# A change to a kernel

A Trainium2 kernel in Tile. Each change is traced through the code before it is run; then its result is given, and at the end why.

## The inputs

The reference program's inputs, by name, type and shape:

~~~text
x: float32 [32, 512, 256]
adj: float32 [512, 512]
L0_gnn_W1: float32 [512, 256]
L0_gnn_b1: float32 [256]
L0_gnn_W2: float32 [256, 1]
L0_gnn_b2: float32 [1]
L0_gnn_Wa: float32 [256, 256]
L0_gnn_ba: float32 [256]
L0_gnn_Wm: float32 [256, 256]
L0_gnn_bm: float32 [256]
L0_gnn_beta1: float32 []
L0_gnn_beta2: float32 []
L0_gnn_beta3: float32 []
L1_gnn_W: float32 [256, 256]
L1_gnn_b: float32 [256]
L2_gnn_W1: float32 [256, 256]
L2_gnn_W2: float32 [256]
L2_gnn_b2: float32 [1]
L2_gnn_bias2: float32 [256]
L3_gnn_W1: float32 [512, 256]
L3_gnn_b1: float32 [256]
L3_gnn_W2: float32 [256, 1]
L3_gnn_b2: float32 [1]
L3_gnn_Wa: float32 [256, 256]
L3_gnn_ba: float32 [256]
L3_gnn_Wm: float32 [256, 256]
L3_gnn_bm: float32 [256]
L3_gnn_beta1: float32 []
L3_gnn_beta2: float32 []
L3_gnn_beta3: float32 []
~~~

## The kernel

This version passes the check below. Parts that the changes do not touch are left out, as marked.

~~~python
from contextlib import ExitStack
import concourse.bass as bass
import concourse.tile as tile
from concourse import mybir
from concourse.masks import make_identity
from concourse._compat import with_exitstack
F32 = mybir.dt.float32
BF16 = mybir.dt.bfloat16
I32 = mybir.dt.int32
AF = mybir.ActivationFunctionType
ALU = mybir.AluOpType
AX = mybir.AxisListType
PSUM = bass.MemoryType.PSUM
P = 128
N = 512
D = 256
NC = N // P
DC = D // P
G = 32
NB = 4
HALF = NC // 2 * P
OWN = 8
PANELS = 2
LINES = PANELS * P
LEAD = 3
LEAD_AT_ENDS = 5
TAIL = 6
CELLS = HALF * N
ITEMS = NC * OWN + 2 * PANELS
SPARE = NC // 2 * OWN * P + LINES
GROUP = NB * D
HELD = 8
def mm(nc, out, pairs):
    for n, (lhsT, rhs) in enumerate(pairs):
        nc.tensor.matmul(out, lhsT, rhs, start=(n == 0), stop=(n == len(pairs) - 1))
class Model:
    def __init__(self, ctx, tc, a):
        nc = self.nc = tc.nc
        self.tc, self.a = tc, a
        const = self.const = ctx.enter_context(tc.tile_pool(name="const", bufs=1))
        self.ident = const.tile([P, P], F32, name="ident")
        make_identity(nc, self.ident)
        self.adj = const.tile([P, NC, N], F32, name="adj")
        for c in range(NC):
            nc.sync.dma_start(self.adj[:, c, :], a["adj"][c * P : (c + 1) * P, :])
        self.g0, self.g3 = self.gnn_first("L0_gnn"), self.gnn_first("L3_gnn")
    def rest(self, temp, psum):
        at = 0
        def raw(shape):
            nonlocal at
            n = shape[-1] * (shape[1] if len(shape) == 3 else 1)
            t = temp[:, at : at + n]
            at += n
            return t.rearrange("p (c d) -> p c d", c=shape[1]) if len(shape) == 3 else t
# ... lines 55 to 61 left out
    def bcast(self, name, n, pool=None):
        t = (pool or self.const).tile([P, n], F32, name=f"bc_{name}")
        self.nc.scalar.dma_start(t, self.a[name].partition_broadcast(P))
        return t
    def load(self, name, shape, view, pool=None):
        t = (pool or self.const).tile(shape, F32, name=f"w_{name}")
        self.nc.scalar.dma_start(t, view)
        return t
    def column(self, name):
        t = self.const.tile([P, DC, 1], F32, name=f"col_{name}")
        self.nc.sync.dma_start(t, self.a[name].rearrange("(c p o) -> p c o", p=P, o=1))
        return t
    def gnn_first(self, L):
# ... lines 75 to 78 left out
        w["W2bc"] = const.tile([P, D], F32, name=f"{L}_W2bc")
        nc.scalar.dma_start(w["W2bc"], a[f"{L}_W2"].rearrange("k o -> (k o)").partition_broadcast(P))
        w["b2"] = self.bcast(f"{L}_b2", 1)
        w["nb2"] = const.tile([P, 1], F32, name=f"{L}_nb2")
        w["bcol"] = const.tile([P, DC, 1], F32, name=f"{L}_bcol")
        if L == "L3_gnn":
            w["bbc"] = const.tile([P, D], F32, name=f"{L}_bbc")
        for key in ("Wa", "Wm"):
            w[key] = const.tile([P, DC, D], F32, name=f"{L}_{key}")
# ... lines 88 to 101 left out
    def gnn_scaled(self, w, beta, biases):
        nc = self.nc
        for key, n in (("Wa", 2), ("Wm", 3)):
            nc.vector.tensor_scalar(w[key], w[key], beta[n], None, ALU.mult)
            col, bc = biases[key]
            if n == 2:
                nc.vector.tensor_scalar(w["bcol"], col, beta[n], None, ALU.mult)
                nc.vector.tensor_scalar(w["bbc"], bc, beta[n], None, ALU.mult)
            else:
                nc.vector.scalar_tensor_tensor(w["bcol"], col, beta[n], w["bcol"], ALU.mult, ALU.add)
                nc.vector.scalar_tensor_tensor(w["bbc"], bc, beta[n], w["bbc"], ALU.mult, ALU.add)
    def others_loads(self, raw):
        nc, a, const = self.nc, self.a, self.const
        self.b_1 = self.column("L1_gnn_b")
        self.w2 = self.column("L2_gnn_W2")
        self.b2 = self.bcast("L2_gnn_b2", 1)
        self.bias2 = self.column("L2_gnn_bias2")
        self.W1_1, self.W1_2 = raw([P, DC, D]), raw([P, DC, D])
        nc.scalar.dma_start(self.W1_1, a["L1_gnn_W"].rearrange("(c p) d -> p c d", p=P))
        nc.scalar.dma_start(self.W1_2, a["L2_gnn_W1"].rearrange("(c p) i -> p c i", p=P))
        self.twob2 = const.tile([P, 1], F32, name="twob2")
        self.WT_1 = const.tile([P, DC, D], F32, name="WT_1")
        self.WT_2 = const.tile([P, DC, D + 1], F32, name="WT_2")
# ... lines 125 to 139 left out
    def adj_turned(self, c, psum):
        pt = psum()
        for r in range(NC):
            self.nc.tensor.transpose(pt[:, r * P : (r + 1) * P], self.adj[:, r, c * P : (c + 1) * P], self.ident)
        return pt
class Counts:
    def __init__(self, ctx, m):
        nc, tc, const = m.nc, m.tc, m.const
        self.lines = const.tile([P, NC], F32, name="lines")
        self.diag = const.tile([P, NC], F32, name="diag")
        self.excess = const.tile([1, 1], I32, name="excess")
        with tc.tile_pool(name="c_sb", bufs=2) as sb, tc.tile_pool(name="c_ps", bufs=1, space=PSUM) as ps:
            ones = sb.tile([P, N], F32, name="c_ones", bufs=1)
            nc.vector.memset(ones, 1.0)
            count = sb.tile([P, NC], F32, name="count", bufs=1)
            there = sb.tile([P, NC], F32, name="c_there", bufs=1)
            for c in range(NC):
                cs, at = slice(c * P, (c + 1) * P), slice(c, c + 1)
                mask = sb.tile([P, N], F32, name="mask")
                nc.vector.scalar_tensor_tensor(
                    mask, m.adj[:, c, :], 0.0, ones, ALU.not_equal, ALU.mult, accum_out=count[:, at]
                )
                junk = sb.tile([P, P], F32, name="djunk")
                nc.vector.scalar_tensor_tensor(
                    junk, m.adj[:, c, cs], 1.0, m.ident, ALU.mult, ALU.mult, accum_out=self.diag[:, at]
                )
            nc.vector.tensor_scalar(there, self.diag, 0.0, None, ALU.not_equal)
            nc.vector.tensor_tensor(count, count, there, ALU.subtract)
            nc.vector.tensor_scalar(self.lines, count, float(-OWN), 0.0, ALU.add, ALU.max)
            pc = ps.tile([1, NC], F32, name="pc")
            nc.tensor.matmul(pc, ones[:, 0:1], self.lines, start=True, stop=True)
            half = sb.tile([1, 2], F32, name="half")
            nc.vector.tensor_reduce(half, pc.rearrange("p (h c) -> p h c", h=2), AX.X, ALU.add)
            most = sb.tile([1, 1], F32, name="most")
            nc.vector.tensor_reduce(most, half, AX.X, ALU.max)
            nc.vector.tensor_scalar(self.excess, most, float(-LINES), None, ALU.add)
def item_of(c, k):
    return c * OWN + k
def panel_of(half, q):
    return NC * OWN + half * PANELS + q
class Edges:
    def __init__(self, m, pool):
        nc = self.nc = m.nc
        self.m = m
        self.iu = pool.tile([P, 2 * PANELS], I32, name="iu")
        self.iv, self.cell = (pool.tile([P, ITEMS], I32, name=n) for n in ("iv", "cell"))
        self.value = pool.tile([P, ITEMS], F32, name="value")
        self.inode = pool.tile([P, 2 * PANELS], I32, name="inode")
        order = [item_of(0, j) for j in range(OWN // 2)]
        for lead, other in ((0, 2), (2, 1), (1, 3)):
            for j in range(OWN // 2):
                order += [item_of(lead, OWN // 2 + j), item_of(other, j)]
        tail = [panel_of(h, q) for h in range(2) for q in range(PANELS)]
        for j in range(OWN // 2):
            order.append(item_of(3, OWN // 2 + j))
            order += tail[j : j + 1]
        self.order = order
    def value_of(self, j):
        k = self.order.index(j)
        return self.value[:, k : k + 1]
    def half_of(self, j):
        return j // OWN // 2 if j < NC * OWN else (j - NC * OWN) // PANELS
    def build(self, counts, adjT, lists, psum, big, tmp):
        nc, m = self.nc, self.m
        n_small = 1024
        def sheet(n):
            nonlocal n_small
            t = fl[:, n_small : n_small + n]
            n_small += n
            return t
# ... lines 210 to 214 left out
        before = fl[:, 0:P]
# ... lines 216 to 229 left out
        spare = sheet(NC * OWN)
# ... lines 231 to 233 left out
        rows = []
        for _ in range(2):
            rows.append(big(F32, 2048).rearrange("p (c a v) -> p c a v", c=2, a=2))
        rows = [rows[c // 2][:, c % 2] for c in range(NC)]
        pb = psum()[:, 0:NC]
        base, end = sheet(NC), sheet(NC)
# ... lines 240 to 265 left out
        for c in (0, 2, 1, 3):
            if c == 1:
# ... lines 268 to 286 left out
                two = tmp.tile([P, 2, 2 * N], F32, name="got", tag="eT")
                for k in range(2 * PANELS):
                    if k < 2:
                        gots.append(two[:, k, :])
                    else:
                        gots.append(tmp.tile([P, 2 * N], F32, name=f"got{k}", tag=("h1", "hT1")[k - 2]))
# ... lines 293 to 331 left out
        yield
    def slots(self, js, v, there, t, start, spare, off=None):
        nc = self.nc
        at = js if off is None else slice(off, off + js.stop - js.start)
        v, there, t, spare = v[:, at], there[:, at], t[:, at], spare[:, at]
# ... lines 337 to 341 left out
        else:
            nc.vector.tensor_tensor(t, v, start, ALU.add)
            nc.vector.tensor_tensor(t, t, spare, ALU.subtract)
        nc.vector.tensor_tensor(t, t, there, ALU.mult)
        nc.vector.tensor_tensor(self.cell[:, js], t, spare, ALU.add)
class Group:
    def __init__(self, sp, w, name):
        self.w = w
        self.table = sp.dram.tile([2 * N, GROUP], F32, name=f"table_{name}")
        self.cells = sp.cells[name[0]]
        self.s = sp.grp.tile([P, ITEMS, NB], F32, name=f"s{name[0]}")
        self.self_s = sp.grp.tile([P, NC, NB], F32, name=f"self_s{name[0]}")
def by_two(t, n=2):
    return t.rearrange("p (c d) -> p c d", c=n)
class Sparse:
    def __init__(self, ctx, m, counts, xr, outr, B):
        self.m, self.nc, self.tc, self.counts = m, m.nc, m.tc, counts
        tc = m.tc
        self.xr, self.outr = xr, outr
        pool = lambda n, b, **k: ctx.enter_context(tc.tile_pool(name=n, bufs=b, **k))
        self.dram = pool("dram", 1, space=bass.MemoryType.DRAM)
        self.cells = {
            k: [self.dram.tile([CELLS + SPARE, NB], F32, name=f"cells_{k}{q}") for q in range(2)] for k in "03"
        }
        self.lists = self.dram.tile([N, 2 * N], F32, name="lists")
        self.x2s = self.dram.tile([B, P, NC, D], F32, name="x2s")
        self.xT, self.x2T = (self.dram.tile([B, P, DC, N], F32, name=n) for n in ("xT", "x2T"))
        self.e = Edges(m, pool("edges", 1))
        self.adjT = pool("adjT1", 1).tile([P, NC, N], F32, name="adjT")
        self.grp = pool("grp", 2)
        self.act, self.small, self.gath = pool("act", 1), pool("small", 2), pool("gath", 5)
        self.ps = pool("ps", 7, space=PSUM)
        self.ps_f1 = pool("ps_f1", 1, space=PSUM)
        self.later, self.bigs, self.given, self.marks = None, 0, None, {}
    def psum(self):
        return self.ps.tile([P, N], F32, name="pst", tag="pst")
    def weave(self, streams):
        order = []
        for k, (_, times, _) in enumerate(streams):
            order += [(at, k, j) for j, at in enumerate(times)]
        due, running = [], set()
        def run(k, j):
            g, times = streams[k][:2]
            room = next(g, None)
            if j == len(times) - 1:
                for _ in g:
                    raise AssertionError("more pieces than told")
            return room
        def fill(upto):
            while len(due) > upto:
                run(*due.pop(0))
        for _, k, j in sorted(order):
            kind, end = streams[k][2], len(streams[k][1]) - 1
            if kind == "fill":
                due.append((k, j))
                fill(HELD if running else 0)
                continue
            if kind == "main" and j == 0:
                running.add(k)
            elif j == 0 and kind != "free":
                fill(0)
            room = run(k, j)
            if kind == "main":
                self.mark()
            if room and due:
                fill(len(due) - (1 if len(due) < HELD // 2 else 2))
            if kind == "main" and j == end:
                running.remove(k)
        fill(0)
    def last_of(self, engine):
        for i in reversed(self.nc.cur_bb.bb.instructions):
            if i.engine == engine:
                return i.name
    def mark(self):
        for engine, names in self.marks.items():
            names.append(self.last_of(engine))
    def behind(self, ins):
        names = self.marks.setdefault(ins.ins.engine, [])
        if len(names) > 1 and names[-2]:
            order = mybir.DependencyInfo(mybir.DependencyClass.NoSync, mybir.DependencyReason.DATA)
            self.tc.add_manual_dep(ins.ins, names[-2], order, reason="behind the middle stage")
    def big(self, dtype, n, layer=None):
        self.bigs += 1
        if layer is None:
            layer = 3 if self.bigs <= NC else 0
        return self.act.tile([P, n], dtype, name="big", tag=f"SA{layer}", bufs=NC)
    def setup(self):
        for w in (self.m.g0, self.m.g3):
            self.nc.vector.tensor_scalar(w["nb2"], w["b2"], -1.0, None, ALU.mult)
        self.zero = self.act.tile([P, GROUP], F32, name="zero", tag="hWa3")
        self.nc.gpsimd.memset(self.zero, 0.0)
        edges = self.built = self.e.build(self.counts, self.adjT, self.lists, self.psum, self.big, self.act)
        for _ in range(NC):
            next(edges)
            yield
        self.rest = self.m.rest(self.big(F32, 2048), self.psum)
        next(self.rest)
        self.zeros(self.cells["0"])
        yield
        for _ in range(NC + 2 * (OWN // 2 + 1)):
            next(edges)
            yield
    def zeros_behind(self):
        self.behind(self.nc.vector.memset(self.zero, 0.0))
        self.zeros(self.cells["3"])
        yield
    def zeros(self, cells):
        for c in cells:
            flat = c[0:CELLS, :].rearrange("(q p a) b -> q p (a b)", q=4, p=P)
            for q in range(4):
                self.nc.gpsimd.dma_start(flat[q], self.zero)
    def setup_behind(self):
        yield from self.built
    def setup_rest(self):
        yield from self.rest
    def turned(self, h, name, tag=None):
        nc = self.nc
        hT = self.act.tile([P, DC, N], F32, name=name, tag=tag or name)
        for c in range(DC):
            pt = self.psum()
            for r in range(NC):
                nc.tensor.transpose(pt[:, r * P : (r + 1) * P], h[:, r, c * P : (c + 1) * P], self.m.ident)
            nc.scalar.copy(hT[:, c, :], pt)
        return hT
    def pre(self, g, b, hT):
        nc, w = self.nc, g.w
        rows = g.table.rearrange("(c p k) (b d) -> p c k b d", p=P, k=2, b=NB)
        for c in range(NC):
            cs = slice(c * P, (c + 1) * P)
            if c % 2 == 0:
                two = [self.psum() for _ in range(2)]
                for k, pp in enumerate(two):
                    ks = slice((c + k) * P, (c + k + 1) * P)
                    nc.tensor.matmul(pp, hT[:, 0, ks], w["W1"][:, 0::DC, :], start=True, stop=False)
            pp = two[c % 2]
            nc.tensor.matmul(pp, hT[:, 1, cs], w["W1"][:, 1::DC, :], start=False, stop=True)
            puv = self.small.tile([P, 2, D], F32, name="puv", bufs=3)
            nc.vector.tensor_tensor(puv[:, 0, :], pp[:, 0:D], w["b1bc"], ALU.add)
            nc.scalar.copy(puv[:, 1, :], pp[:, D:])
            both = self.small.tile([P, D], F32, name="both", bufs=1)
            nc.vector.tensor_tensor(both, pp[:, D:], puv[:, 0, :], ALU.add)
            nc.vector.scalar_tensor_tensor(
                both, both, 0.0, w["W2bc"], ALU.max, ALU.mult, accum_out=g.self_s[:, c, b : b + 1]
            )
            self.settle()
            self.later = lambda c=c, puv=puv: nc.sync.dma_start(rows[:, c, :, b, :], puv)
            yield
    def settle(self):
        if self.later:
            self.later()
        self.later = None
    def exp_of(self, w, t):
        self.behind(self.nc.scalar.activation(t, t, AF.Exp, bias=w["nb2"], scale=-1.0))
    def sigmoid_of(self, t):
        self.behind(self.nc.vector.tensor_scalar(t, t, 1.0, None, ALU.add))
        self.nc.vector.reciprocal(t, t)
    def put(self, g, half, at, s):
        self.nc.gpsimd.indirect_dma_start(
            out=g.cells[half], out_offset=bass.IndirectOffsetOnAxis(ap=at, axis=0), in_=s, in_offset=None
        )
    def fetch(self, rows, g, at):
        self.nc.gpsimd.indirect_dma_start(
            out=rows, out_offset=None, in_=g.table, in_offset=bass.IndirectOffsetOnAxis(ap=at, axis=0)
        )
    def edges(self, g, spare=()):
        nc, e, w = self.nc, self.e, g.w
        flat = "p c b -> p (c b)"
        own = g.self_s.rearrange(flat)
        ready, fetched = [], {}
        lead = LEAD_AT_ENDS if spare else LEAD
        tags = [None] * 5 + list(spare)
        mine = {}
        places = g.table.rearrange("(c p k) n -> c k p n", p=P, k=2)
        def own_1():
            self.sigmoid_of(own)
            diag = self.counts.diag.unsqueeze(2).to_broadcast([P, NC, NB])
            nc.vector.tensor_tensor(g.self_s, g.self_s, diag, ALU.mult)
            for q in range(2):
                diagonal = g.cells[q][q * HALF : q * HALF + HALF * (N + 1), :]
                diagonal = diagonal.rearrange("(c p a) b -> p c a b", p=P, a=N + 1)[:, :, 0, :]
                nc.sync.dma_start(diagonal, g.self_s[:, 2 * q : 2 * q + 2, :])
        def run_1(ks):
            self.sigmoid_of(g.s[:, ks, :].rearrange(flat))
            value = e.value[:, ks].unsqueeze(2).to_broadcast([P, ks.stop - ks.start, NB])
            nc.vector.tensor_tensor(g.s[:, ks, :], g.s[:, ks, :], value, ALU.mult)
            for k in range(ks.start, ks.stop):
                j = e.order[k]
                ready.append((e.half_of(j), e.cell[:, j : j + 1], g.s[:, k, :]))
        def fetch(n):
            j = e.order[n]
            c = j // OWN
            if c >= NC or c not in mine:
                t = self.gath.tile([P, GROUP], F32, name="mine", bufs=3)
                if c < NC:
                    nc.sync.dma_start(t, places[c, 0])
                    mine[c] = t
                else:
                    self.fetch(t, g, e.iu[:, j - NC * OWN : j - NC * OWN + 1])
            else:
                t = mine[c]
            if tag := tags[n % len(tags)]:
                rows = self.act.tile([P, GROUP], F32, name="rows_more", tag=tag)
            else:
                rows = self.gath.tile([P, GROUP], F32, name="rows")
            self.fetch(rows, g, e.iv[:, j : j + 1])
            fetched[n] = rows, t
        def put():
            at = next((n for n, r in enumerate(ready) if r[0] != self.half), 0)
            if ready:
                r = ready.pop(at)
                self.half = r[0]
                self.put(g, *r)
        def sums(k, rows):
            for b in range(NB):
                part = rows[:, b * D : (b + 1) * D]
                self.behind(nc.scalar.activation(part, part, AF.Identity, accum_out=g.s[:, k, b : b + 1]))
        summed = []
        self.half = 1
        for n in range(lead):
            fetch(n)
# ... lines 562 to 564 left out
        for k in range(ITEMS):
            for _ in range(2 if spare and len(ready) > 2 else 1):
                put()
            rows, other = fetched.pop(k)
            self.behind(nc.vector.tensor_tensor(rows, rows, other, ALU.add))
            if k + lead < ITEMS:
                fetch(k + lead)
            if summed:
                summed.pop(0)()
            if spare or k % 2 == 1 and k < ITEMS - 3:
                by_entry = rows.rearrange("p (b d) -> p b d", b=NB)
                w2 = w["W2bc"].unsqueeze(1).to_broadcast([P, NB, D])
                nc.vector.scalar_tensor_tensor(by_entry, by_entry, 0.0, w2, ALU.max, ALU.mult)
                summed.append(lambda k=k, rows=rows: sums(k, rows))
                if spare:
                    summed.pop(0)()
            else:
                for b in range(NB):
                    part = rows[:, b * D : (b + 1) * D]
                    at = g.s[:, k, b : b + 1]
                    nc.vector.scalar_tensor_tensor(part, part, 0.0, w["W2bc"], ALU.max, ALU.mult, accum_out=at)
            if k % 4 == 3 or k >= ITEMS - 3:
                ks = slice(done, k + 1)
                near = spare or k >= ITEMS - 5
# ... lines 589 to 594 left out
        for _, f in todo:
            f()
        for _ in range(TAIL - 1):
# ... lines 598 to 602 left out
    def load(self, g, layer):
        tiles = []
        for c in range(NC):
            t = self.act.tile([P, N, NB], F32, name=f"SA{layer}", bufs=NC)
            cells = g.cells[c // 2][c % 2 * P * N : (c % 2 + 1) * P * N, :]
            self.nc.gpsimd.dma_start(t.rearrange("p v b -> p (v b)"), cells.rearrange("(p v) b -> p (v b)", p=P))
            tiles.append(t)
        return tiles
    def hWa(self, g, hT, layer, hWa=None):
        nc, w = self.nc, g.w
        if hWa is None:
            hWa = self.act.tile([P, NC, D], F32, name=f"hWa{layer}")
        for c in range(0, NC, 2):
            pp = self.psum()
            for k in range(2):
                cs = slice((c + k) * P, (c + k + 1) * P)
                mm(nc, pp[:, k * D : (k + 1) * D], [(hT[:, d, cs], w["Wa"][:, d, :]) for d in range(DC)])
            nc.scalar.copy(hWa[:, c : c + 2, :], by_two(pp))
            yield hWa
    def mhT(self, h, hT, layer, mhT=None):
        nc = self.nc
        if mhT is None:
            mhT = self.act.tile([P, DC, N], F32, name=f"mhT{layer}")
        for c in range(DC):
            pm = self.psum()
            mm(nc, pm, [(h[:, r, c * P : (c + 1) * P], self.m.adj[:, r, :]) for r in range(NC)])
            nc.vector.tensor_tensor(mhT[:, c, :], pm, hT[:, c, :], ALU.mult)
            yield mhT
    def first(self, g, i):
        def load(b):
            h = self.act.tile([P, NC, D], F32, name="h0", tag="h", bufs=2)
            self.nc.sync.dma_start(h, self.xr[i + b])
            return h
        h = load(0)
        for b in range(NB):
            ahead = load(b + 1) if b < NB - 1 else None
            hT = self.turned(h, "hT0", "hT")
            yield
            self.nc.scalar.dma_start(self.xT[i + b], hT)
            yield from self.pre(g, b, hT)
            h = ahead
        self.settle()
    def middle_before(self, g0, i):
        self.given = []
        for b in range(NB):
            h, hT = self.fresh(i + b)
            hT = hT()
            both = self.big(F32, 2048, 3).rearrange("p (k n) -> p k n", k=2)
            hWa = both[:, 0, :].rearrange("p (c d) -> p c d", c=NC)
            mhT = both[:, 1, :].rearrange("p (c n) -> p c n", c=DC)
            for _ in self.hWa(g0, hT, 0, hWa):
                yield
            for _ in self.mhT(h, hT, 0, mhT):
                yield
            self.given.append((hWa, mhT))
    def middle(self, g0, g3, i):
        SA = self.load(g0, 0)
        given, self.given = self.given, None
        h, hT = self.fresh(i, given)
        hT = hT()
        hWa = None
        if not given:
            for hWa in self.hWa(g0, hT, 0):
                yield
        flat = self.flat(SA, 0)
        for b in range(NB):
            keep = [h, hT, hWa, flat]
            yield from self.middle_one(g0, g3, b, i + b, SA, keep, given)
            h, hT, hWa, flat = keep
        self.settle()
    def flat(self, SA, b):
        flat = self.act.tile([P, NC, N], F32, name="flat", tag="eT")
        for r in range(NC):
            self.nc.scalar.copy(flat[:, r, :], SA[r][:, :, b])
        return flat
    def fresh(self, i, given=None):
        h = None
        if not given:
            h = self.act.tile([P, NC, D], F32, name="h1")
            self.nc.sync.dma_start(h, self.xr[i])
        def turned():
            hT = self.act.tile([P, DC, N], F32, name="hT1")
            self.nc.sync.dma_start(hT, self.xT[i])
            return hT
        return h, turned
    def middle_one(self, g0, g3, b, i, SA, keep, given):
        nc, m, w = self.nc, self.m, g0.w
        act, small, psum = self.act, self.small, self.psum
        h, hT, hWa, flat = keep
# ... lines 692 to 697 left out
        sums = []
# ... lines 699 to 715 left out
        zW = act.tile([P, NC, D], F32, name="zW", tag="hWa0")
# ... lines 717 to 728 left out
        yT = act.tile([P, DC, N], F32, name="yT")
# ... lines 730 to 735 left out
        feats = act.tile([P, NC, D + 1], F32, name="feats", tag="mhT0")
        eT = act.tile([P, NC, N], F32, name="eT")
# ... lines 738 to 754 left out
        fcol = small.tile([P, NC, 1], F32, name="fcol", bufs=1)
        nc.vector.tensor_scalar(fcol, feats[:, :, D : D + 1], m.twob2, None, ALU.add)
        f1 = self.ps_f1.tile([P, N], F32, name="f1")
# ... lines 758 to 762 left out
        for ic in range(NC):
            cols = small.tile([P, 4], F32, name="cols", bufs=4)
            mn, total, rs = (cols[:, k : k + 1] for k in range(3))
            ex = small.tile([P, N], F32, name="ex", bufs=4)
# ... lines 767 to 783 left out
        xT = yT
        for c in range(DC):
# ... lines 786 to 789 left out
            yield c == DC - 1
        nc.sync.dma_start(self.x2T[i], xT)
        if more:
            keep[3] = self.flat(SA, b + 1)
        yield from self.pre(g3, b, xT)
        for c in range(0, NC, 2):
# ... lines 796 to 800 left out
            x2 = small.tile([P, 2, D], F32, name="x2", tag="ex", bufs=4)
            nc.scalar.copy(x2, by_two(pt))
            nc.scalar.dma_start(self.x2s[i][:, c : c + 2, :], x2)
            yield
    def put_back(self, eT, ic, ex):
        nc = self.nc
        pt = self.psum()
        for jc in range(NC):
            js = slice(jc * P, (jc + 1) * P)
            nc.tensor.transpose(pt[:, js], ex[:, js], self.m.ident)
        nc.scalar.copy(eT[:, :, ic * P : (ic + 1) * P], by_two(pt, NC))
    def x2_of(self, i):
        h = self.act.tile([P, NC, D], F32, name="h3", tag="h", bufs=2)
        self.nc.sync.dma_start(h, self.x2s[i])
        return h
    def x2T_of(self, i):
        hT = self.act.tile([P, DC, N], F32, name="hT3", tag="hT")
        self.nc.sync.dma_start(hT, self.x2T[i])
        return hT
    def last_before(self, g, i):
        self.ends = []
        for b in range(NB):
            h, hT = self.x2_of(i + b), self.x2T_of(i + b)
            both = self.big(F32, 2048, 0).rearrange("p (k n) -> p k n", k=2)
            hWa = both[:, 0, :].rearrange("p (c d) -> p c d", c=NC)
            mhT = both[:, 1, :].rearrange("p (c n) -> p c n", c=DC)
            for _ in self.hWa(g, hT, 3, hWa):
                yield
            for _ in self.mhT(h, hT, 3, mhT):
                yield
            self.ends.append((hWa, mhT))
    def last_behind(self, g, i):
        ahead = [self.x2_of(i), self.x2_of(i + 1)]
        SA = self.load(g, 3)
        for b in range(NB):
            o = ahead.pop(0)
            yield from self.sums(g, b, o, o, SA, *self.ends[b])
            self.nc.sync.dma_start(self.outr[i + b], o)
            if b < NB - 2:
                ahead.append(self.x2_of(i + b + 2))
    def sums(self, g, b, h, o, SA, hWa, mhT):
        nc, w = self.nc, g.w
        bias = w["bbc"].unsqueeze(1).to_broadcast([P, 2, D])
        for c in range(0, NC, 2):
            both = slice(c, c + 2)
            nc.vector.scalar_tensor_tensor(o[:, both, :], h[:, both, :], w["beta1"], bias, ALU.mult, ALU.add)
        halves = []
        for c in range(0, NC, 2):
            pz = self.psum()
            for k in range(2):
                cs = slice((c + k) * P, (c + k + 1) * P)
                for r in range(NC):
                    nc.tensor.matmul(
                        pz[:, k * D : (k + 1) * D], SA[r][:, cs, b], hWa[:, r, :], start=(r + k == 0), stop=False
                    )
            halves.append(pz)
            yield
        for c, pz in zip(range(0, NC, 2), halves):
            for k in range(2):
                cs = slice((c + k) * P, (c + k + 1) * P)
                for d in range(DC):
                    nc.tensor.matmul(
                        pz[:, k * D : (k + 1) * D], mhT[:, d, cs], w["Wm"][:, d, :], start=False, stop=(k * d == 1)
                    )
            nc.vector.tensor_tensor(o[:, c : c + 2, :], by_two(pz), o[:, c : c + 2, :], ALU.add)
            yield
    def last(self, g, i):
        nc = self.nc
        h, hT = self.x2_of(i), self.x2T_of(i)
        SA = self.load(g, 3)
        ahead = self.x2_of(i + 1)
        done = None
        for b in range(NB):
            for hWa in self.hWa(g, hT, 3):
                yield
            if done is not None:
                nc.sync.dma_start(self.outr[i + b - 1], done)
                if b < NB - 1:
                    ahead = self.x2_of(i + b + 1)
            for mhT in self.mhT(h, hT, 3):
                yield
            if b < NB - 1:
                hT = self.x2T_of(i + b + 1)
            yield from self.sums(g, b, h, h, SA, hWa, mhT)
            done, h = h, ahead
        nc.sync.dma_start(self.outr[i + NB - 1], done)
def even(n):
    return [1.0] * n
FIRST, LAST, AHEAD, BEHIND = even(NB * 5 + 1), even(NB * 8 + 1), even(NB * 4 + 1), even(NB * 4 + 1)
def spread(shares, a, b):
    times, at = [], 0.0
    for share in shares:
        times.append(a + (b - a) * at / sum(shares))
        at += share
    return times
def edge_times(ahead, a, b, behind, lead=LEAD):
    step = (b - a) / ITEMS
    first = [ahead + j * min(step, (a - ahead) / lead) for j in range(lead)]
    return first + spread(even(ITEMS), a, b) + spread(even(TAIL), b, behind)
def middle_shares(given):
    hWa = [] if given else [1.7, 1.7]
    shares = list(hWa)
    for b in range(NB):
        more = hWa if b < NB - 1 else []
        shares += [] if given else [2.8, 2.8]
        shares += [3.4, 3.4, 1.0, 2.7]
        shares += [1.7, 3.4, 2.8, 4.5] + [0.9] * NC
        shares += [0.4, 0.4, 0.4, 1.0, 0.4, 1.0] + more + [1.5, 1.5]
        shares += [2.8, 4.5] + [0.4] * NC + [0.5, 0.5]
    return shares + [0.1]
@with_exitstack
def sparse_path(ctx, m, counts, xr, outr, B):
    sp = Sparse(ctx, m, counts, xr, outr, B)
    last = B // NB - 1
    streams = [
        (sp.setup(), spread(even(NC + 1 + NC + 2 * (OWN // 2 + 1) + 1), -0.40, -0.295), ""),
        (sp.setup_behind(), spread(even(2 * (OWN // 2 + 1) + 2 * PANELS + 4), -0.285, -0.16), ""),
        (sp.setup_rest(), spread(even(7), -0.26, -0.20), ""),
        (sp.zeros_behind(), spread(even(2), 0.15, 0.2), ""),
    ]
    for t in range(last + 1):
        g0, g3 = Group(sp, m.g0, f"0_{t}"), Group(sp, m.g3, f"3_{t}")
        start, end = (max(0.0, k - 0.47) for k in (t, t + 1))
        if t == 0:
            first = spread(FIRST, -0.385, -0.30)
            edges0 = edge_times(-0.292, -0.27, -0.03, -0.02, LEAD_AT_ENDS)
        elif t == 1:
            first = spread(FIRST, -0.28, -0.06)
            edges0 = edge_times(0.02, 0.07, start - 0.06, start - 0.04)
        else:
            first = spread(FIRST, start - 0.86, start - 0.6)
            edges0 = edge_times(start - 0.552, start - 0.505, start - 0.06, start - 0.04)
        edges3 = edge_times(end + 0.003, end + 0.05, end + 0.48, end + 0.54)
        behind = end + 0.56, end + 1.13
        if t == last - 1:
            edges3 = edge_times(end + 0.003, end + 0.05, end + 0.46, end + 0.5)
            behind = end + 0.7, end + 1.06
        if t == last:
            end -= 0.2
            edges3 = edge_times(end + 0.003, end + 0.02, end + 0.45, end + 0.46, LEAD_AT_ENDS)
            behind = end + 0.29, end + 0.45
        streams += [
            (sp.first(g0, t * NB), first, "fill"),
            (sp.edges(g0, ("yT", "mhT0", "hWa0") if t == 0 else ()), edges0, ""),
            (sp.middle(g0, g3, t * NB), spread(middle_shares(t == 0), start, end), "main"),
            (sp.edges(g3, ("yT", "h1", "hT1") if t == last else ()), edges3, "free"),
        ]
        if t == 0:
            streams.append((sp.middle_before(g0, 0), spread(AHEAD, -0.15, -0.03), ""))
        if t < last:
            streams.append((sp.last(g3, t * NB), spread(LAST, *behind), "fill"))
        else:
            streams.append((sp.last_before(g3, t * NB), spread(AHEAD, *behind), ""))
            streams.append((sp.last_behind(g3, t * NB), spread(BEHIND, end + 0.5, end + 0.6), ""))
    sp.weave(streams)
@with_exitstack
def dense_path(ctx, m, xr, outr, B):
    nc, tc, a = m.nc, m.tc, m.a
    keep = ctx.enter_context(tc.tile_pool(name="keep", bufs=1))
    act = ctx.enter_context(tc.tile_pool(name="dact", bufs=1))
    hidp = ctx.enter_context(tc.tile_pool(name="hid", bufs=4))
    small = ctx.enter_context(tc.tile_pool(name="dsmall", bufs=2))
    ps_s = ctx.enter_context(tc.tile_pool(name="ps_s", bufs=2, space=PSUM))
    ps = ctx.enter_context(tc.tile_pool(name="dps", bufs=5, space=PSUM))
    def psum(n=N):
        t = ps.tile([P, N], F32, name="dpst", tag="dpst")
        return t[:, 0:n]
    q_bc = keep.tile([P, DC, P], F32, name="q_bc")
    ones_row = keep.tile([1, P], F32, name="ones_row")
    nc.vector.memset(ones_row, 1.0)
    for _ in m.rest(keep.tile([P, 2048], F32, name="raw"), psum):
# ... lines 972 to 974 left out
    adjT = keep.tile([P, NC, N], F32, name="adjT")
# ... lines 976 to 978 left out
    for w in (m.g0, m.g3):
        w = dict(w)
        L = w["L"]
        slide = keep.tile([P, DC, 2 * G - 1], F32, name=f"{L}_slide")
        nc.vector.memset(slide, 0.0)
        w2 = keep.tile([P, DC, 1], F32, name=f"{L}_w2")
# ... lines 985 to 987 left out
        b1 = keep.tile([P, DC, 1], F32, name=f"{L}_b1c")
# ... lines 989 to 991 left out
    g0, g3 = weights
    b_1 = keep.tile([1, D], F32, name="row_b_1")
    nc.gpsimd.dma_start(b_1, a["L1_gnn_b"].partition_broadcast(1))
    bias2 = keep.tile([P, D], F32, name="bc_bias2")
    nc.gpsimd.dma_start(bias2, a["L2_gnn_bias2"].partition_broadcast(P))
    def transposed(src, name):
        t = act.tile([P, DC, N], F32, name=name, tag="srcT", bufs=2)
        for c in range(DC):
            pt = psum()
            for r in range(NC):
                nc.tensor.transpose(pt[:, r * P : (r + 1) * P], src[:, r, c * P : (c + 1) * P], m.ident)
            nc.vector.tensor_copy(t[:, c, :], pt)
        return t
    def gnn(h, w, dest):
        hT = transposed(h, "dhT")
        puT = act.tile([P, DC, N], F32, name="puT")
        pvT = act.tile([P, DC, N], F32, name="pvT")
# ... lines 1009 to 1016 left out
        mT = act.tile([P, DC, N], F32, name="mT")
# ... lines 1018 to 1021 left out
        SA = act.tile([P, NC, N], F32, name="dSA")
        turn = 0
        for uc in range(NC):
            s = ps_s.tile([P, N], F32, name="ds")
            for t in range(G):
                for kc in range(DC):
                    hid = hidp.tile([P, P // G, N], F32, name="hid")
# ... lines 1029 to 1046 left out
        aT = act.tile([P, DC, N], F32, name="aT")
# ... lines 1048 to 1062 left out
    def layer1(z):
        msgT = act.tile([P, DC, N], F32, name="msgT")
# ... lines 1065 to 1068 left out
        y = act.tile([P, NC, D], F32, name="y")
# ... lines 1070 to 1078 left out
    def layer2(y):
        yT = transposed(y, "dyT")
        f1 = act.tile([P, N], F32, name="df1")
# ... lines 1082 to 1084 left out
        feats = act.tile([P, NC, D + 1], F32, name="dfeats")
        fcol = act.tile([P, NC, 1], F32, name="dfcol")
        yb = act.tile([P, NC, D], F32, name="dyb")
# ... lines 1088 to 1094 left out
        o = act.tile([P, NC, D], F32, name="dx2")
        for ic in range(NC):
            t = small.tile([P, N], F32, name="dlogit")
            nc.vector.tensor_scalar(t, f1, fcol[:, ic, :], None, ALU.add)
            l = small.tile([P, N], F32, name="dleaky")
            nc.vector.scalar_tensor_tensor(l, t, 0.01, t, ALU.mult, ALU.max)
            nc.vector.tensor_tensor(l, l, m.adj[:, ic, :], ALU.add)
            mx = small.tile([P, 1], F32, name="dmx")
            nc.vector.tensor_reduce(mx, l, AX.X, ALU.max)
            nmx = small.tile([P, 1], F32, name="dnmx")
            nc.vector.tensor_scalar(nmx, mx, -1.0, None, ALU.mult)
            ex = small.tile([P, N], F32, name="dex")
# ... lines 1107 to 1111 left out
            eT = small.tile([P, N], F32, name="deT")
# ... lines 1113 to 1115 left out
            rs = small.tile([P, 1], F32, name="drs")
# ... lines 1117 to 1119 left out
    with tc.For_i(0, B, 1) as i:
        h = act.tile([P, NC, D], F32, name="dh")
        nc.sync.dma_start(h, xr[bass.ds(i, 1)].rearrange("b p c d -> p (b c) d"))
        z = act.tile([P, NC, D], F32, name="dz")
        gnn(h, g0, lambda vc: z[:, vc, :])
        x2 = layer2(layer1(z))
        o = act.tile([P, NC, D], F32, name="do")
# ... lines 1127 to 1129 left out
def adj_seq_kernel(ctx: ExitStack, tc: tile.TileContext, a: dict, out: bass.AP):
    nc = tc.nc
    x = a["x"]
    B = x.shape[0]
# ... lines 1134 to 1136 left out
    counts = Counts(ctx, m)
# ... lines 1138 to 1142 left out
_GNN = ["W1", "b1", "W2", "b2", "Wa", "ba", "Wm", "bm", "beta1", "beta2", "beta3"]
_INS = (
# ... lines 1145 to 1149 left out
_OUT = ((32, 512, 256), "float32")
def kernel(**inputs):
# ... lines 1152 to 1158 left out
    for name in _INS:
        v = _np.ascontiguousarray(_np.atleast_1d(inputs[name]))
        arrays[f"in_{name}_dram"] = v
        args[name] = nc.dram_tensor(f"in_{name}_dram", v.shape, _mybir.dt.from_np(v.dtype), kind="ExternalInput").ap()
    shape, dtype = _OUT
    out = nc.dram_tensor("out_0_dram", shape, _mybir.dt.from_np(_np.dtype(dtype)), kind="ExternalOutput").ap()
# ... lines 1165 to 1169 left out
~~~

## The check

Each version is built for the chip and then run in the instruction-level simulator with its race detector on. The run must end, and the outputs must be finite and agree with the reference within bounds. A version can fail by a data race, a semaphore race, a deadlock, NaN or inf, wrong values, a read of memory that it has not written, or a refusal by the build. The simulator fills memory that was never written with NaN and refuses most reads of bytes that still belong to an earlier tile. Tile gives a tile its slot at its first write; tiles of one tag take their slots in the order in which the code first writes them, while other ready work may be reordered; a deadlock over slots is found when the kernel is built.

## Change 1, to the kernel above

~~~diff
--- before.py
+++ after.py
@@ -18,6 +18,7 @@
 DC = D // P
 G = 32
 NB = 4
+HB = NB // 2
 HALF = NC // 2 * P
 OWN = 8
 PANELS = 2
@@ -345,12 +346,13 @@
         nc.vector.tensor_tensor(t, t, there, ALU.mult)
         nc.vector.tensor_tensor(self.cell[:, js], t, spare, ALU.add)
 class Group:
-    def __init__(self, sp, w, name):
-        self.w = w
-        self.table = sp.dram.tile([2 * N, GROUP], F32, name=f"table_{name}")
-        self.cells = sp.cells[name[0]]
-        self.s = sp.grp.tile([P, ITEMS, NB], F32, name=f"s{name[0]}")
-        self.self_s = sp.grp.tile([P, NC, NB], F32, name=f"self_s{name[0]}")
+    def __init__(self, sp, w, name, nb=NB):
+        self.w, self.nb = w, nb
+        self.table = sp.dram.tile([2 * N, nb * D], F32, name=f"table_{name}")
+        self.cells = sp.cells[name.partition("_")[0]]
+        by_b = "p (k b) -> p k b"
+        self.s = sp.grp.tile([P, ITEMS * NB], F32, name=f"s{name[0]}")[:, 0 : ITEMS * nb].rearrange(by_b, b=nb)
+        self.self_s = sp.grp.tile([P, NC * NB], F32, name=f"self_s{name[0]}")[:, 0 : NC * nb].rearrange(by_b, b=nb)
 def by_two(t, n=2):
     return t.rearrange("p (c d) -> p c d", c=n)
 class Sparse:
@@ -361,7 +363,8 @@
         pool = lambda n, b, **k: ctx.enter_context(tc.tile_pool(name=n, bufs=b, **k))
         self.dram = pool("dram", 1, space=bass.MemoryType.DRAM)
         self.cells = {
-            k: [self.dram.tile([CELLS + SPARE, NB], F32, name=f"cells_{k}{q}") for q in range(2)] for k in "03"
+            k: [self.dram.tile([CELLS + SPARE, nb], F32, name=f"cells_{k}_{q}") for q in range(2)]
+            for k, nb in (("0", NB), ("3", NB), ("3a", HB), ("3b", HB))
         }
         self.lists = self.dram.tile([N, 2 * N], F32, name="lists")
         self.x2s = self.dram.tile([B, P, NC, D], F32, name="x2s")
@@ -442,14 +445,15 @@
             next(edges)
             yield
     def zeros_behind(self):
-        self.behind(self.nc.vector.memset(self.zero, 0.0))
-        self.zeros(self.cells["3"])
-        yield
+        for k in ("3", "3a", "3b"):
+            self.behind(self.nc.vector.memset(self.zero, 0.0))
+            self.zeros(self.cells[k])
+            yield
     def zeros(self, cells):
         for c in cells:
             flat = c[0:CELLS, :].rearrange("(q p a) b -> q p (a b)", q=4, p=P)
             for q in range(4):
-                self.nc.gpsimd.dma_start(flat[q], self.zero)
+                self.nc.gpsimd.dma_start(flat[q], self.zero[:, 0 : flat.shape[2]])
     def setup_behind(self):
         yield from self.built
     def setup_rest(self):
@@ -465,7 +469,7 @@
         return hT
     def pre(self, g, b, hT):
         nc, w = self.nc, g.w
-        rows = g.table.rearrange("(c p k) (b d) -> p c k b d", p=P, k=2, b=NB)
+        rows = g.table.rearrange("(c p k) (b d) -> p c k b d", p=P, k=2, b=g.nb)
         for c in range(NC):
             cs = slice(c * P, (c + 1) * P)
             if c % 2 == 0:
@@ -503,18 +507,18 @@
         self.nc.gpsimd.indirect_dma_start(
             out=rows, out_offset=None, in_=g.table, in_offset=bass.IndirectOffsetOnAxis(ap=at, axis=0)
         )
-    def edges(self, g, spare=()):
-        nc, e, w = self.nc, self.e, g.w
+    def edges(self, g, spare=(), panels=None):
+        nc, e, w, nb = self.nc, self.e, g.w, g.nb
         flat = "p c b -> p (c b)"
         own = g.self_s.rearrange(flat)
         ready, fetched = [], {}
         lead = LEAD_AT_ENDS if spare else LEAD
         tags = [None] * 5 + list(spare)
-        mine = {}
+        mine, held = {}, {}
         places = g.table.rearrange("(c p k) n -> c k p n", p=P, k=2)
         def own_1():
             self.sigmoid_of(own)
-            diag = self.counts.diag.unsqueeze(2).to_broadcast([P, NC, NB])
+            diag = self.counts.diag.unsqueeze(2).to_broadcast([P, NC, nb])
             nc.vector.tensor_tensor(g.self_s, g.self_s, diag, ALU.mult)
             for q in range(2):
                 diagonal = g.cells[q][q * HALF : q * HALF + HALF * (N + 1), :]
@@ -522,7 +526,7 @@
                 nc.sync.dma_start(diagonal, g.self_s[:, 2 * q : 2 * q + 2, :])
         def run_1(ks):
             self.sigmoid_of(g.s[:, ks, :].rearrange(flat))
-            value = e.value[:, ks].unsqueeze(2).to_broadcast([P, ks.stop - ks.start, NB])
+            value = e.value[:, ks].unsqueeze(2).to_broadcast([P, ks.stop - ks.start, nb])
             nc.vector.tensor_tensor(g.s[:, ks, :], g.s[:, ks, :], value, ALU.mult)
             for k in range(ks.start, ks.stop):
                 j = e.order[k]
@@ -530,8 +534,10 @@
         def fetch(n):
             j = e.order[n]
             c = j // OWN
-            if c >= NC or c not in mine:
-                t = self.gath.tile([P, GROUP], F32, name="mine", bufs=3)
+            if j in held:
+                t = held.pop(j)
+            elif c >= NC or c not in mine:
+                t = self.gath.tile([P, GROUP], F32, name="mine", bufs=3)[:, 0 : nb * D]
                 if c < NC:
                     nc.sync.dma_start(t, places[c, 0])
                     mine[c] = t
@@ -540,11 +546,17 @@
             else:
                 t = mine[c]
             if tag := tags[n % len(tags)]:
-                rows = self.act.tile([P, GROUP], F32, name="rows_more", tag=tag)
+                rows = self.act.tile([P, GROUP], F32, name="rows_more", tag=tag)[:, 0 : nb * D]
             else:
-                rows = self.gath.tile([P, GROUP], F32, name="rows")
+                rows = self.gath.tile([P, GROUP], F32, name="rows")[:, 0 : nb * D]
             self.fetch(rows, g, e.iv[:, j : j + 1])
             fetched[n] = rows, t
+        def hold():
+            js = [j for j in e.order if j >= NC * OWN]
+            t = self.act.tile([P, 2 * GROUP // (nb * D), nb * D], F32, name="held", tag=panels)
+            for k, j in enumerate(js):
+                held[j] = t[:, k, :]
+                self.fetch(held[j], g, e.iu[:, j - NC * OWN : j - NC * OWN + 1])
         def put():
             at = next((n for n, r in enumerate(ready) if r[0] != self.half), 0)
             if ready:
@@ -552,7 +564,7 @@
                 self.half = r[0]
                 self.put(g, *r)
         def sums(k, rows):
-            for b in range(NB):
+            for b in range(nb):
                 part = rows[:, b * D : (b + 1) * D]
                 self.behind(nc.scalar.activation(part, part, AF.Identity, accum_out=g.s[:, k, b : b + 1]))
         summed = []
@@ -565,6 +577,8 @@
         for k in range(ITEMS):
             for _ in range(2 if spare and len(ready) > 2 else 1):
                 put()
+            if k == LEAD_AT_ENDS and panels:
+                hold()
             rows, other = fetched.pop(k)
             self.behind(nc.vector.tensor_tensor(rows, rows, other, ALU.add))
             if k + lead < ITEMS:
@@ -572,14 +586,14 @@
             if summed:
                 summed.pop(0)()
             if spare or k % 2 == 1 and k < ITEMS - 3:
-                by_entry = rows.rearrange("p (b d) -> p b d", b=NB)
-                w2 = w["W2bc"].unsqueeze(1).to_broadcast([P, NB, D])
+                by_entry = rows.rearrange("p (b d) -> p b d", b=nb)
+                w2 = w["W2bc"].unsqueeze(1).to_broadcast([P, nb, D])
                 nc.vector.scalar_tensor_tensor(by_entry, by_entry, 0.0, w2, ALU.max, ALU.mult)
                 summed.append(lambda k=k, rows=rows: sums(k, rows))
                 if spare:
                     summed.pop(0)()
             else:
-                for b in range(NB):
+                for b in range(nb):
                     part = rows[:, b * D : (b + 1) * D]
                     at = g.s[:, k, b : b + 1]
                     nc.vector.scalar_tensor_tensor(part, part, 0.0, w["W2bc"], ALU.max, ALU.mult, accum_out=at)
@@ -601,12 +615,15 @@
             put()
         yield
     def load(self, g, layer):
-        tiles = []
+        tiles, nb = [], g.nb
+        per = NB // nb
         for c in range(NC):
-            t = self.act.tile([P, N, NB], F32, name=f"SA{layer}", bufs=NC)
+            if c % per == 0:
+                tile = self.act.tile([P, N * NB], F32, name=f"SA{layer}", bufs=NC)
+            t = tile[:, c % per * N * nb : (c % per + 1) * N * nb]
             cells = g.cells[c // 2][c % 2 * P * N : (c % 2 + 1) * P * N, :]
-            self.nc.gpsimd.dma_start(t.rearrange("p v b -> p (v b)"), cells.rearrange("(p v) b -> p (v b)", p=P))
-            tiles.append(t)
+            self.nc.gpsimd.dma_start(t, cells.rearrange("(p v) b -> p (v b)", p=P))
+            tiles.append(t.rearrange("p (v b) -> p v b", b=nb))
         return tiles
     def hWa(self, g, hT, layer, hWa=None):
         nc, w = self.nc, g.w
@@ -791,7 +808,7 @@
         nc.sync.dma_start(self.x2T[i], xT)
         if more:
             keep[3] = self.flat(SA, b + 1)
-        yield from self.pre(g3, b, xT)
+        yield from self.pre(g3[b // g3[0].nb], b % g3[0].nb, xT)
         for c in range(0, NC, 2):
             pt = psum()
             for k in range(2):
@@ -817,27 +834,26 @@
         hT = self.act.tile([P, DC, N], F32, name="hT3", tag="hT")
         self.nc.sync.dma_start(hT, self.x2T[i])
         return hT
-    def last_before(self, g, i):
+    def last_before(self, w, i):
         self.ends = []
-        for b in range(NB):
-            h, hT = self.x2_of(i + b), self.x2T_of(i + b)
+        for b, tag in enumerate(("hT", "hWa0", "hT", "mhT0")):
+            hT = self.act.tile([P, DC, N], F32, name="hT3", tag=tag)
+            self.nc.sync.dma_start(hT, self.x2T[i + b])
+            h = self.x2_of(i + b)
             both = self.big(F32, 2048, 0).rearrange("p (k n) -> p k n", k=2)
             hWa = both[:, 0, :].rearrange("p (c d) -> p c d", c=NC)
             mhT = both[:, 1, :].rearrange("p (c n) -> p c n", c=DC)
-            for _ in self.hWa(g, hT, 3, hWa):
+            for _ in self.hWa(w, hT, 3, hWa):
                 yield
             for _ in self.mhT(h, hT, 3, mhT):
                 yield
             self.ends.append((hWa, mhT))
     def last_behind(self, g, i):
-        ahead = [self.x2_of(i), self.x2_of(i + 1)]
+        hs = [self.x2_of(i + b) for b in range(g.nb)]
         SA = self.load(g, 3)
-        for b in range(NB):
-            o = ahead.pop(0)
-            yield from self.sums(g, b, o, o, SA, *self.ends[b])
+        for b, o in enumerate(hs):
+            yield from self.sums(g, b, o, o, SA, *self.ends.pop(0))
             self.nc.sync.dma_start(self.outr[i + b], o)
-            if b < NB - 2:
-                ahead.append(self.x2_of(i + b + 2))
     def sums(self, g, b, h, o, SA, hWa, mhT):
         nc, w = self.nc, g.w
         bias = w["bbc"].unsqueeze(1).to_broadcast([P, 2, D])
@@ -886,7 +902,7 @@
         nc.sync.dma_start(self.outr[i + NB - 1], done)
 def even(n):
     return [1.0] * n
-FIRST, LAST, AHEAD, BEHIND = even(NB * 5 + 1), even(NB * 8 + 1), even(NB * 4 + 1), even(NB * 4 + 1)
+FIRST, LAST, AHEAD, BEHIND = even(NB * 5 + 1), even(NB * 8 + 1), even(NB * 4 + 1), even(HB * 4 + 1)
 def spread(shares, a, b):
     times, at = [], 0.0
     for share in shares:
@@ -916,10 +932,12 @@
         (sp.setup(), spread(even(NC + 1 + NC + 2 * (OWN // 2 + 1) + 1), -0.40, -0.295), ""),
         (sp.setup_behind(), spread(even(2 * (OWN // 2 + 1) + 2 * PANELS + 4), -0.285, -0.16), ""),
         (sp.setup_rest(), spread(even(7), -0.26, -0.20), ""),
-        (sp.zeros_behind(), spread(even(2), 0.15, 0.2), ""),
+        (sp.zeros_behind(), [0.17, 0.5, 0.75, 0.76], ""),
     ]
     for t in range(last + 1):
-        g0, g3 = Group(sp, m.g0, f"0_{t}"), Group(sp, m.g3, f"3_{t}")
+        g0 = Group(sp, m.g0, f"0_{t}")
+        ends = (("3a", HB), ("3b", HB)) if t == last else (("3", NB),)
+        g3 = [Group(sp, m.g3, f"{k}_{t}", nb) for k, nb in ends]
         start, end = (max(0.0, k - 0.47) for k in (t, t + 1))
         if t == 0:
             first = spread(FIRST, -0.385, -0.30)
@@ -933,25 +951,30 @@
         edges3 = edge_times(end + 0.003, end + 0.05, end + 0.48, end + 0.54)
         behind = end + 0.56, end + 1.13
         if t == last - 1:
-            edges3 = edge_times(end + 0.003, end + 0.05, end + 0.46, end + 0.5)
-            behind = end + 0.7, end + 1.06
+            edges3 = edge_times(end + 0.003, end + 0.05, end + 0.41, end + 0.44)
+            behind = end + 0.5, end + 0.9
         if t == last:
             end -= 0.2
-            edges3 = edge_times(end + 0.003, end + 0.02, end + 0.45, end + 0.46, LEAD_AT_ENDS)
-            behind = end + 0.29, end + 0.45
+            half = start + 0.55 * (end - start)
+            streams += [
+                (sp.edges(g3[0]), edge_times(half, half + 0.02, end - 0.02, end), "free"),
+                (sp.edges(g3[1], ("yT", "h1", "hT1"), "eT"), edge_times(end + 0.003, end + 0.02, end + 0.3, end + 0.31, LEAD_AT_ENDS), "free"),
+                (sp.last_before(g3[0], t * NB), spread(AHEAD, end + 0.105, end + 0.19), ""),
+                (sp.last_behind(g3[0], t * NB), spread(BEHIND, end + 0.2, end + 0.26), ""),
+                (sp.last_behind(g3[1], t * NB + HB), spread(BEHIND, end + 0.32, end + 0.4), ""),
+            ]
+        else:
+            streams += [
+                (sp.edges(g3[0]), edges3, "free"),
+                (sp.last(g3[0], t * NB), spread(LAST, *behind), "fill"),
+            ]
         streams += [
             (sp.first(g0, t * NB), first, "fill"),
             (sp.edges(g0, ("yT", "mhT0", "hWa0") if t == 0 else ()), edges0, ""),
             (sp.middle(g0, g3, t * NB), spread(middle_shares(t == 0), start, end), "main"),
-            (sp.edges(g3, ("yT", "h1", "hT1") if t == last else ()), edges3, "free"),
         ]
         if t == 0:
             streams.append((sp.middle_before(g0, 0), spread(AHEAD, -0.15, -0.03), ""))
-        if t < last:
-            streams.append((sp.last(g3, t * NB), spread(LAST, *behind), "fill"))
-        else:
-            streams.append((sp.last_before(g3, t * NB), spread(AHEAD, *behind), ""))
-            streams.append((sp.last_behind(g3, t * NB), spread(BEHIND, end + 0.5, end + 0.6), ""))
     sp.weave(streams)
 @with_exitstack
 def dense_path(ctx, m, xr, outr, B):
~~~

### Trace

1. The hunks, in order.
 - `HB = 2`.
 - `Group` takes `nb`. Its table is `[1024, nb*D]`, its cells key is `name.partition("_")[0]`, and `s` and `self_s` become slices of flat tiles with unchanged names `s3`, `self_s3` (pool `grp`, 2 bufs).
 - `cells` gains "3a" and "3b", each 2 wide.
 - `zeros_behind` loops over three keys; `zeros` slices `self.zero`.
 - `pre`, `edges` and `load` use `g.nb`. `edges` gains `held` and `hold()`, under tag `panels` ("eT").
 - `middle_one` picks a group from the list `g3`.
 - `last_before` uses tags hT, hWa0, hT, mhT0; `last_behind` runs per half group.
 - The stream table and times change: zeros_behind has 4 times, and the last trip has two edge streams.

2. Names and cells. `"3a_7".partition("_")[0]` is "3a", "0_0" gives "0", "3_2" gives "3". B = 32, so last = 7. The DRAM names are `cells_3_0`, `cells_3a_0` and so on, all distinct. `name[0]` is "3" for both halves, so `s3` keeps one tag. Its tiles are [128, 36*4] floats with ITEMS = 36, as before. The half slice `[:, 0:72]` viewed as (k b), b = 2 gives 36 x 2. Sizes agree.

3. Slots of `s3`. With two bufs, t = 6 takes one, t = 7 takes two (3a, 3b). 3a follows t = 5's release and 3b follows t = 6's. First writes: for `self_s3`, `pre` of the middle; for `s3`, the edges. t = 6's edges run from 6.533 to 6.97 (end = 6.53). The 3a edges start at half. Here start = 6.53, end = 7.53 - 0.2 = 7.33, half = 6.53 + 0.55*0.8 = 6.97. 3b's self_s is first written at pre of b = 2, soon after 6.97; it waits for t = 6's `own_1` and diagonal, near 6.62. Does that wait close a cycle? t = 6's edges end at 6.53+0.44 = 6.97, and the release depends only on t = 6's instructions. First writes take slots in code order, and t = 6's uses are written at or before that point.

4. Is 3a's table complete when its edges fetch? `pre(g3[0], 0..1)` happens in middle b = 0, 1. `middle_shares(False)`: hWa is [1.7,1.7], sum 3.4. Per b: 5.6 + 10.5 + (1.7+3.4+2.8+4.5 = 12.4) + 3.6 = 32.1; then 0.4*3+1+0.4+1 = 3.6, +3.4 (more), +3.0; then 2.8+4.5+1.6+1.0 = 9.9. That makes 52.0 with `more`, 48.6 for the last. Total = 3.4+52*3+48.6+0.1 = 208.1. After b = 1: 3.4+104 = 107.4, a fraction of 0.516. half is at 0.55, after it. The last `pre` store is held in `self.later` until the next `settle`. That comes in b = 2's `pre`, at the earliest near 107.4+42 = 149 (0.72), unless something settles before it.

5. So does the 3a edge stream read a table whose last row block has not been stored? `pre` sets `self.later` for c = 3, b = 1: `rows[:, 3, :, 1, :] <- puv`. The printed callers of `settle` are `pre` (at each c, after the vector work), the end of `first` and the end of `middle`. `first` for t = 7 runs at start-0.86 to start-0.6, and no later `first` exists. Between 0.516 and 0.55 of the trip, a remaining `settle` could sit in the lines left out of `middle_one` (796 to 800, 692 to 697) or of `edges` (562 to 564). In the kernel before, the flush at `middle`'s end served the last entry, and edges began at end + 0.003. Whether unseen lines of `edges` settle is undecided by print.

6. Consequence if nothing settles. `fetch(0)` of 3a at half loads `places[0, 0]` for c = 0 and gathers `e.iv` rows of all 1024 table rows. The table tile is in DRAM under Tile; rows of c = 3, entry b = 1 (columns 256 to 511) would be unwritten when the gather is traced. An indirect read of the whole table before that write in program order is a read of memory never written. Then the later store would be a write after read. Lines 562 to 564 stand directly after the lead fetches and hold `done`/`todo` setup, which is where `done` and `todo` must be defined; three lines fit those plus a yield. The lead loop `for n in range(lead): fetch(n)` must yield per fetch, since `edge_times` allots `lead` times; the first fetch happens before any of those lines.

7. Does `pre` itself flush earlier? For c = 0 to 3: `self.settle()` then `self.later = ...`, `yield`. After c = 3's yield, the generator returns to `middle_one`'s transposes of `x2`: printed lines hold `nc.scalar.copy(x2...)`, `nc.scalar.dma_start(self.x2s...)`, `yield`. Lines 796 to 800 sit between `for c in range(0, NC, 2):` and `x2 = small.tile`. The identical excerpt pattern is in the diff context: "for c in range(0, NC, 2): pt = psum(); for k in range(2):" and the rest are transposes: 796 is `pt = psum()`, 797 `for k in range(2):`, 798 to 800 an inner loop over DC and the transpose. No settle fits there.

8. Could 692 to 697 settle at the top of `middle_one`'s b = 2? Those six lines follow `h, hT, hWa, flat = keep`; the `mhT` pieces are likely there. The two `mhT` yields (2.8 each) fall at 107.4 and 110.2, in fractions 0.516 and 0.530, before 0.55. A settle there cannot be ruled out, but nothing printed needs one: in the earlier kernel the store for b = 1 could ride until b = 2's pre.

9. `hold` next. ITEMS 36; `2*GROUP//(nb*D)` = 2048/512 = 4 slots, js = 4 panels. Tag "eT" has shape [128, 4, 512], 8 KiB, matching `eT`. It runs at k = 5 of 3b's edges, after middle's end at 7.33. `fetch` uses `held.pop(j)` for n ≥ 10; at k = 5, lead 5, the first in-loop fetch is n = 10, after `hold()`. The panels in `order` sit from 4+24+1 = 29 on. This closes.

10. Zeros. For width 2, cells: 131072 rows, /(4*128) = 256 rows x 2 = 512 columns; `zero[:, 0:512]`. For width 4, 1024. Tag hWa3 for `zero` is taken again by `last`'s `hWa`, first at 1.03+; `zeros_behind` now runs at 0.17, 0.5, 0.75, 0.76. t = 0's `last` starts at 0.53+0.56 = 1.09, later than 0.75. Sound. 3a's first put is far after.

11. `load` with nb = 2: per = 2, tile [128, 2048], t = 1024 columns each. `sums` reads `SA[r][:, cs, b]`, which fits. `last_before` is passed `g3[0]` and uses `w.w` through `hWa`. `ends.pop(0)` yields four, two per half. SA3: 3a takes two slots, 3b two, NC = 4. In `last_behind` the `h` tag has two bufs; the second half waits for the first's stores, which are already traced. Fine.

12. Ordering of the stream list: `sorted(order)` compares times, then k, so placing edges before `middle` matters only on ties. In the last trip, `edges(g3[0])` spans 6.97 to 7.33 alongside middle b = 2, 3, whose own rows go to 3b's table. The stale-store question in steps 5 to 8 stays the one open fault; the old stream order gave `settle` at middle's end before any g3 edge.

13. Weighing. Shapes, slots and tags check out. The held-back store of entry 1's last 128 rows is the riskiest: by every printed line, settle for it comes at about 0.72 of the trip, while 3a's gathers begin at 0.55, and the diff adds no settle. Rows c = 3 of the new 3a table, columns 256 to 511, would then be read unwritten. The forecast is a read of memory never written, softened by the unseen lines of `middle_one`.

Verdict before the run: it reads memory that it has not written, or goes out of bounds (chance of passing: 30 in 100).

### Result

The version produced NaN or inf.

~~~text
NonfiniteError: table_3a_7_5388 has 1536 nan elements, 2.34375% of the runs that the gather moves
~~~

## Trying a fix

Step 5 found it: `table_3a_7` is gathered while the c = 3 store of entry 1 waits in `self.later`. The percentage gives 65536 elements, 128 rows of 512; 1536 NaN are six missing 256-wide halves. The store must be issued when `pre` ends, before `half`.

~~~diff
--- before.py
+++ after.py
@@ -810,4 +810,5 @@
             keep[3] = self.flat(SA, b + 1)
         yield from self.pre(g3[b // g3[0].nb], b % g3[0].nb, xT)
+        self.settle()
         for c in range(0, NC, 2):
             pt = psum()
~~~

The generator resumes after the fourth `pre` piece at the first x2 piece, before 0.516 of the trip, while the gathers of 3a start at 0.55, so its table is complete in program order. The store waits only for work traced earlier, so no slot cycle should arise. The remaining risk is a second fault in the 3b panels, the narrow cells or the final loads that the NaN hid; their printed shapes agree. Chance of passing: 87 in 100.

The patched version passed the check.

The run confirms that issuing the held store before the 3a gathers ends the NaN, and that the build finds no slot deadlock; the patched version was not run on a chip. The patch cures the fault. It flushes after every entry on every trip, though the first half group's last entry alone needs it, and so gives up the deferral between entries. By the printed code, a flush at the start of `edges`, before its first fetch, would also serve; it was not run.

## Why change 1 failed

The rule comes from the code and the message: a gather from a float table in DRAM, placed in program order before the only write of its bytes, finds the simulator's NaN fill.

Before the change, `middle` ended with `self.settle()`, and g3's edges began at `end + 0.003`, so no block of a g3 table was still held.

A chip would be harmed too (not run): by the code's order, the gather reads stale HBM bytes, giving wrong edge scores.

The trace in hindsight. The forecast named the true cause: the unwritten read shows up as NaN. Step 5 decided it, by listing the callers of `settle`; step 4's sum of 107.4 of 208.1 (0.516) recounts correctly.

False in step 4: "near 107.4+42 = 149 (0.72)". Entry 2's first `pre` piece is at 107.4 + 49.4 = 156.8, or 0.753. Step 13 repeats "at about 0.72 of the trip", and its "last 128 rows" are 128 nodes: the store of `puv` fills half of each of 256 table rows. False in step 10: "first at 1.03+"; the same step's 0.53 + 0.56 = 1.09 is right. Loose in step 3: entry 2's `pre` starts at 6.53 + 0.753 * 0.8, or 7.13, not "soon after 6.97". Loose in step 9: the in-loop fetches begin with n = 5 at k = 0, n = 10 is the first after `hold()`, and only the panels at 29, 31, 33 and 35 come from `held`. None of these changes the finding.

Steps 5 to 8 leaned on left-out lines of `middle_one` and `edges`. The failing run, and the pass of the patched version with one added `settle`, bear out that none of them settles in time. Step 6's contents for `edges` and step 8's for `middle_one` were guesses.

To carry over. When a consumer is moved earlier than its producer loop's end, check each write that a deferred callback still holds, and find which call flushes the last one before the first read.
